# A change to a kernel

A Trainium2 kernel in raw Bass. Each change is traced through the code before it is run; then its result is given, and at the end why.

## The inputs

From the reference program:

~~~python
kernel_name = 'mk_vit_tower_postln_d2_tok_img768_r4_590d81'
~~~

The reference program's inputs, by name, type and shape:

~~~text
x: float32 [32, 96, 96, 3]
L0_tok_W_proj: float32 [768, 192]
L0_tok_b_proj: float32 [192]
L0_tok_cls_token: float32 [1, 1, 192]
L0_tok_pos_embedding: float32 [37, 192]
L0_attn_U_Q: float32 [96, 192]
L0_attn_V_Q: float32 [192, 96]
L0_attn_U_K: float32 [96, 192]
L0_attn_V_K: float32 [192, 96]
L0_attn_U_V: float32 [96, 192]
L0_attn_V_V: float32 [192, 96]
L0_attn_bias_q: float32 [192]
L0_attn_bias_k: float32 [192]
L0_attn_bias_v: float32 [192]
L0_attn_M_U: float32 [16, 64]
L0_attn_M_V: float32 [64, 16]
L0_ffn_slots: float32 [64, 192]
L0_ffn_scale: float32 [64]
L0_ffn_fc1_weight: float32 [64, 192, 768]
L0_ffn_fc1_bias: float32 [64, 768]
L0_ffn_fc2_weight: float32 [64, 768, 192]
L0_ffn_fc2_bias: float32 [64, 192]
L0_ffn_norm_weight: float32 [192]
L1_attn_Wq: float32 [192, 384]
L1_attn_Wk: float32 [192, 384]
L1_attn_Wv: float32 [192, 192]
L1_attn_lambda_p: float32 [12, 1, 1]
L1_attn_Wo: float32 [192, 192]
L1_attn_bo: float32 [192]
L1_ffn_P: float32 [8, 192, 16]
L1_ffn_C: float32 [8, 64, 16]
L1_ffn_W1: float32 [8, 64, 16, 32]
L1_ffn_b1: float32 [8, 64, 32]
L1_ffn_W2: float32 [8, 64, 32, 16]
L1_ffn_b2: float32 [8, 64, 16]
L1_ffn_G1: float32 [128, 64]
L1_ffn_g1b: float32 [64]
L1_ffn_G2: float32 [64, 192]
L1_ffn_g2b: float32 [192]
~~~

## The kernel

This version passes the check below. Parts that the changes do not touch are left out, as marked.

~~~python
from contextlib import ExitStack
import concourse.bass as bass
from concourse import mybir
B, T, D = 32, 37, 192
NPATCH = T - 1
PD = 768
PC = PD // 128
NH, HD = 12, 16
HH = NH // 2
FH = D // 2
R0 = 96
RM = 64
SLOTS = 64
HID = 768
HC = HID // 128
PAIRS = B // 2
QP = 4
QB = 2 * QP
QUADS = PAIRS // QP
QT = QB * T
ROWS = 64 + T
GS = 4
GROUPS = SLOTS // GS
TOK = B * T
SEG, SR, SM, SH, SK, SG = 8, 16, 64, 32, 4, 64
CH = SM * SH // 128
TC = 396
TP = 3 * TC
TT = 10
TZ = TT * 128
PARTS = 3
ZR = 6 * SR + PARTS
# ... lines 33 to 35 left out
WORK = 12400
def tower(nc, io):
# ... lines 38 to 42 left out
    ds = bass.ds
    def spread(ap, axis, n):
        ap = ap.unsqueeze(axis)
        shape = list(ap.shape)
        shape[axis] = n
        return ap.to_broadcast(shape)
    def nth(step, per, n):
        return step * per + n
    def settle(eng, s, value):
        eng.wait_ge(s, value)
        eng.sem_inc(s_settled, 1)
    with ExitStack() as ctx:
# ... lines 55 to 60 left out
        TALL, SHORT = GS * HID, GS * HID // 2
        FC2 = HC * GS * D
        KH, ZW = 2 * QB * HH * T, SEG * TP // 2
        W1_WORDS = SEG * SM * SH // 2
        W1_AT = PARTS * 4 * TZ // 2 + ZW + 2 * 128 + 2 * SG + D
        early = sb("early", [128, PC * QB * T + PC * D + KH + 2 * SLOTS * B])
        stream = sb("stream", [128, W1_AT + W1_WORDS])
        def tenant(home, rows, at, shape, dt=f32):
            n = 1
            for x in shape:
                n *= x
            words = n // (2 if dt == bf16 else 1)
            ap = home[0:rows, at:at + words]
            if dt != f32:
                ap = ap.bitcast(dt)
            names = "abcde"[:len(shape)]
            kw = {c: x for c, x in zip(names, shape)}
            return ap.rearrange(f"p ({' '.join(names)}) -> p {' '.join(names)}", **kw)
        class Tenants:
            def __init__(self, home, at=0):
                self.home, self.at = home, at
            def __call__(self, shape, dt=f32):
                ap = tenant(self.home, shape[0], self.at, shape[1:], dt)
# ... lines 84 to 86 left out
                self.at += n // (2 if dt == bf16 else 1)
                assert self.at <= self.home.shape[1], (self.at, self.home.shape)
                return ap
        patches = tenant(early, 128, 0, [PC, QB, T])
# ... lines 91 to 97 stand in the diff
        fc2 = tenant(stream, 128, 2 * (TALL + SHORT), [2, HC, GS, D])
        fc1_b = tenant(stream, GS, 2 * (TALL + SHORT + FC2), [2, HID])
        k_heads1 = tenant(stream, FH, 12 * D, [2, 2, QB, HH, T])
        w1s = tenant(stream, ZR, W1_AT, [SEG, SM * SH], bf16)
# ... lines 102 to 106 left out
        gate_parts = tenant(stream, 128, 0, [PARTS, 4, TZ], bf16)
        zs = tenant(stream, ZR, PARTS * 4 * TZ // 2, [SEG, TP], bf16)
        ws = tenant(early, PARTS * 32, 0, [2 * SEG, TP], bf16)
# ... lines 110 to 117 left out
        prep = Tenants(early, PC * QB * T + PC * D + KH)
# ... lines 119 to 129 left out
        middle = sb("middle", [128, PARTS * 4 * 64 + SM // 8 * 64])
# ... lines 131 to 135 left out
        b2s = w([128, PARTS, 4, 128], bf16)
        gate_sel = w([PARTS * 32, SM // 8, 128], bf16)
        bias_qm = sb("bias_qm", [FH, 2])
        bias_km = sb("bias_km", [FH, 2, HH])
        slots = prep([SLOTS, D])
        slot_scale = sb("slot_scale", [SLOTS, 1])
        slot_n = sb("slot_n", [SLOTS, 4])
        slot_dir = prep([SLOTS, D])
        slots_t = sb("slots_t", [FH, 2, SLOTS])
        slot_sel = sb("slot_sel", [GS, 128])
# ... lines 146 to 149 left out
        work = sb("work", [128, WORK])
        w = Tenants(work)
        v_blk = w([128, QB, HH, 2 * (HD + 1)])
# ... lines 153 to 166 left out
        shared = w.at
        H_STRIDE = 64
        h_t = w([FH, 2, QB, H_STRIDE])
        q_t = w([FH, 2, 2, QB * T])
        sq = attn2
        shifted = w([128, 2, NH, T])
        probs_t = w([128, 2, HH, ROWS])
        tok_t = w([FH, QP, 2, ROWS])
# ... lines 175 to 181 stand in the diff
        dw2 = r([128, QP, T])
        disp = r([128, QP, SLOTS])
        ce = r([128, QP, SLOTS])
        de = r([128, QP, T])
        cw = sb("cw", [128, QP, 2 * SLOTS])
        w = Tenants(work, shared)
        tall_ring = w([128, 2, GS * B])
        short_ring = w([128, 2, GS * B])
# ... lines 190 to 192 left out
        moe_end = w.at
        w = Tenants(work)
        w2 = w([128, CH, SEG, 32])
        unit_at = w.at
        act_out = w([128, 4, 416])
        gated = w([128, 8, 416])
        unit_end = w.at
        z = w([128, TZ])
        mlp_out = w([128, 2, 416])
        left_a = w([128, SEG * SM])
        gate_t = w([128, SEG * SM])
# ... lines 204 to 207 left out
        w = Tenants(work, unit_at)
        z_parts = w([128, PARTS, TP], bf16)
        z_left = tenant(work, 128, unit_end + TZ, [TP])
        scored_b = w([128, 2, SEG, SM + SK])
        gate_e_b = w([128, SEG * SM])
        gate_b = w([128, SEG * SM])
        left_b = w([128, SEG * SM])
        top8_b = w([128, SEG, 8])
        top4_b = w([128, SEG, 8])
        top_e_b = w([128, SEG, SK])
        gate_sum_b = w([128, 2, SEG])
        assert w.at <= unit_end
        w = Tenants(early)
        scored_c = w([128, 2, SEG, SM + SK])
        gate_e_c = w([128, SEG * SM])
        gate_c = w([128, SEG * SM])
        left_c = w([128, SEG * SM])
        top8_c = w([128, SEG, 8])
        top4_c = w([128, SEG, 8])
        top_e_c = w([128, SEG, SK])
        gate_sum_c = w([128, 2, SEG])
        scored = [tenant(rowc[:, :, :].rearrange("p a d -> p (a d)"), 128, 0, [2, SEG, SM + SK]), scored_b, scored_c]
        gate_e = [tenant(cw[:, :, :].rearrange("p j s -> p (j s)"), 128, 0, [SEG * SM]), gate_e_b, gate_e_c]
        gate = [tenant(early, 128, SEG * TP + SEG * SM, [SEG * SM]), gate_b, gate_c]
        gate_left = [left_a, left_b, left_c]
        top8, top4 = [top8_a, top8_b, top8_c], [top4_a, top4_b, top4_c]
        top_e, gate_sum = [top_e_a, top_e_b, top_e_c], [gate_sum_a, gate_sum_b, gate_sum_c]
        w = Tenants(early)
        y2 = w([128, PAIRS, D])
        x3_t = w([FH, 2, B, T])
        comb_r = w([128, QP, ROWS])
        P = ctx.enter_context(nc.psum_tensor("P", [128, 8, 512], f32))
# ... lines 240 to 251 left out
        s_consts = sem("s_consts_set")
# ... lines 253 to 265 left out
        s_xp = sem("s_xn_pairs")
# ... lines 267 to 286 left out
        def pe_turn(pe, L, it, src, ready, per, past=0):
            for j in range(QP):
                pe.wait_ge(ready, nth(it, per, past * per + j + 1))
                for kc in range(2):
                    at = ((j % 2) * 2 + kc) * 128
                    mm = pe.transpose(P[0:FH, 4 + j // 2, at:at + ROWS],
# ... lines 293 to 295 left out
        def take_turned(eng, copy, L, it, g, dst):
            eng.wait_ge(L["h_turned"], nth(it, 2, g + 1))
            src = P[0:FH, 4 + g, :].rearrange("p (j k e r) -> p j k e r", j=2, k=2, e=2)
            for j in range(2):
                copy(dst[:, :, 4 * g + 2 * j:4 * g + 2 * j + 2, 0:T], src[:, j, :, :, 0:T]).then_inc(L["h_t"], 1)
        def pe_qk(pe, L, it, which, w_q, w_k):
            pe.wait_ge(L["h_t"], nth(it, QP, QP))
            for m in which:
                for w, at, made in ((w_q, 4 * m, "q_made"), (w_k, 4 * m + 2, "k_made")):
                    for mc in range(2):
                        for kc in range(2):
                            mm = pe.matmul(P[0:FH, at + mc, 0:QT], w[:, kc, m * D + mc * FH:m * D + (mc + 1) * FH],
                                           h_t[:, kc, :, 0:T], start=(kc == 0), stop=(kc == 1))
                        mm.then_inc(L[made], 1)
# ... lines 310 to 315 left out
        def pe_v(pe, L, it, maps, w_v):
# ... lines 317 to 319 left out
            for b in range(QB):
                for e in range(2):
                    for kc in range(2):
                        mm = pe.matmul(P[64 * e:64 * e + T, v_bank(maps) + b // 4, (b % 4) * FH:(b % 4 + 1) * FH],
                                       h_t[:, kc, b, 0:T], w_v[:, kc, e * FH:(e + 1) * FH],
                                       start=(kc == 0), stop=(kc == 1), skip_group_check=True)
                if b % 4 == 3:
                    mm.then_inc(L["v_made"], 1)
        def pe_scores(pe, L, it, maps, u, k_heads):
# ... lines 329 to 335 left out
            for e in range(2):
                b = 2 * j + e
                for mc in range(2):
                    mm = pe.matmul(P[64 * e:64 * e + T, u % 2, mc * HH * T:(mc + 1) * HH * T],
                                   q_t[:, m, mc, b * T:(b + 1) * T], k_heads[:, m, mc, b, :, :],
                                   start=True, stop=True, skip_group_check=True)
# ... lines 342 to 352 left out
        def pe_mix(pe, L, it, maps, u):
# ... lines 354 to 359 left out
            for e in range(2):
                for hp in range(HH):
                    w2 = 2 * (HD + 1)
                    mm = pe.matmul(P[64 * e:64 * e + T, mix_bank(maps, u), hp * w2:(hp + 1) * w2],
                                   probs_t[0:ROWS, u % 2, hp, 64 * e:64 * e + T], v_blk[0:ROWS, 2 * j + e, hp, :],
                                   start=True, stop=True, skip_group_check=True)
            mm.then_inc(L["mixed"], 1)
        def pe_attention(pe, L, it, maps, k_heads, after_first=None, before_turn=None, beside_mix=None):
# ... lines 368 to 403 left out
        def dve_v(dve, L, it, maps, bias):
            for half in range(2):
                dve.wait_ge(L["v_made"], nth(it, 2, half + 1))
                for e in range(2):
                    rows = slice(64 * e, 64 * e + T)
                    src = P[rows, v_bank(maps) + half, 0:4 * FH].rearrange("p (b h d) -> p b h d", b=4, d=HD)
                    dst = v_blk[rows, 4 * half:4 * half + 4, :, e * (HD + 1):e * (HD + 1) + HD]
# ... lines 411 to 416 left out
        def dve_softmax(dve, L, it, maps, u):
# ... lines 418 to 423 left out
            dve.tensor_tensor(shifted[0:ROWS, u % 2, :, :], src, spread(row_max[0:ROWS, u % 2, :], 2, T),
                              ALU.subtract).then_inc(L["shifted"], 1)
# ... lines 426 to 435 left out
        def act_attention(act, L, it, maps, after_first=None):
# ... lines 437 to 444 left out
        def dve_norm(dve, L, it, maps, u):
# ... lines 446 to 461 left out
            dve.tensor_tensor(out, o[:, :, 0:HD], spread(by, 2, HD), ALU.mult).then_inc(L["normed"], 1)
            if m:
                dve.wait_ge(L["normed"], nth(it, U, u + 1))
                dve.tensor_tensor(attn[0:ROWS, j, :], attn[0:ROWS, j, :], attn2[0:ROWS, j % 2, :],
                                  ALU.subtract).then_inc(L["mapped"], 1)
        def dve_attention(dve, L, it, maps, between=None):
# ... lines 468 to 475 left out
        def pe_turn_rows(pe, it, src, ready, turned, bank):
            for j in range(QP):
                pe.wait_ge(ready, nth(it, QP, j + 1))
                for kc in range(2):
                    at = ((j % 2) * 2 + kc) * ROWS
# ... lines 481 to 499 left out
        def ln_scale(dve, L, it, src, dst):
            dve.wait_ge(L["rstd"], nth(it, 1, 1))
            for j in range(QP):
                dve.tensor_scalar(dst[0:ROWS, j, :], src[0:ROWS, j, :], mv[0:ROWS, j, 0:1], rstd[0:ROWS, j:j + 1],
                                  ALU.subtract, ALU.mult).then_inc(L["h_out"], 1)
# ... lines 505 to 558 left out
        s_zc = sem("s_z_taken")
        s_zp = sem("s_z_split_steps")
# ... lines 561 to 576 left out
        s_g0 = sem("s_gate_first_part")
        s_g1 = sem("s_gate_second_part")
        s_g2 = sem("s_gate_third_part")
        s_gl = sem("s_gate_rest")
        s_ws = sem("s_gate_parts_stacked")
# ... lines 582 to 604 left out
        def moe_sync(sp):
# ... lines 606 to 609 left out
            def gather(groups, at, to):
                for u in range(2):
                    sp.wait_ge(s_yd[u], 16 + 16 * (groups // 2))
                for e in range(2):
                    sp.dma_start(y2[64 * e + at:64 * e + to, :, :],
                                 y_dram.rearrange("s (p e) d -> e s p d", e=2)[e, at:to]).then_inc(s_y2, 16)
# ... lines 616 to 624 left out
            for dst, name in ((w_q1, "w_q1"), (w_k1, "w_k1"), (w_v1, "w_v1"), (w_o1, "w_o1")):
                sp.dma_start(dst, io[name]).then_inc(s_late, 16)
            gather(GROUPS - 4, 0, SLOTS - 4 * GS)
            for g in (GROUPS - 2, GROUPS - 1):
                store(g)
            gather(GROUPS, SLOTS - 4 * GS, SLOTS)
            for dst, name in ((z_proj, "z_proj"), (out1_w, "out1_w"), (out2_w, "out2_w"),
                              (score_w, "score_w")):
                sp.dma_start(dst, io[name]).then_inc(s_late2, 16)
            sp.wait_ge(s_split_out, 16 * 5)
            w1v = w1_dram.rearrange("n (s r) c -> n r s c", r=SR)
            for k, part in enumerate((0, 0, 0, 1, 1, 2)):
                sp.dma_start(w1s[SR * k:SR * (k + 1), :, :], w1v[part]).then_inc(s_w1s, 16)
            b1v = b1_dram.rearrange("n (o s a) c -> n o s (a c)", o=1, s=SEG)
            for part in range(PARTS):
                sp.dma_start(w1s[6 * SR + part:6 * SR + part + 1, :, :], b1v[part]).then_inc(s_w1s, 16)
        def moe_pe(pe):
            def first(it, u):
                pe.wait_ge(s_fc1_b[u], nth(it, 16, 16))
                for n in range(2):
                    pe.matmul(P[:, 2 * u + n, 0:HID // 2], slot_sel[:, :], fc1_b[:, u, n * (HID // 2):(n + 1) * (HID // 2)],
                              start=True, stop=False, skip_group_check=True)
                pe.wait_ge(s_yr, nth(it, 6, 3 * u + 3))
                pe.wait_ge(s_fc1[u], nth(it, 16, 16))
                for n in range(2):
                    for j in range(GS):
                        pe.matmul(P[32 * j:32 * j + B, 2 * u + n, 0:HID // 2], tall_ring[:, u, B * j:B * (j + 1)],
                                  fc1_tall[:, u, j, n * (HID // 2):(n + 1) * (HID // 2)],
                                  start=False, stop=False, skip_group_check=True)
                pe.wait_ge(s_fc1_short[u], nth(it, 16, 16))
                for n in range(2):
                    for j in range(GS):
                        mm = pe.matmul(P[32 * j:32 * j + B, 2 * u + n, 0:HID // 2], short_ring[:, u, B * j:B * (j + 1)],
                                       fc1_short[:, u, j % 2, n * (HID // 2):(n + 1) * (HID // 2)],
                                       start=False, stop=True, skip_group_check=True)
                mm.then_inc(s_hid, 1)
            def second(it, u):
# ... lines 662 to 667 left out
                pe.matmul(P[:, 6 + u, 0:D], slot_sel[:, :], fc2_b[:, u, :],
                          start=True, stop=False, skip_group_check=True)
                pe.wait_ge(s_ht, nth(it, 2, u + 1))
                for c in range(HC):
                    for j in range(GS):
                        mm = pe.matmul(P[32 * j:32 * j + B, 6 + u, 0:D], hidden_t[:, u, c, B * j:B * (j + 1)],
                                       fc2[:, u, c, j, :], start=False, stop=(c == HC - 1), skip_group_check=True)
# ... lines 675 to 684 left out
        def moe_act(act):
            act.wait_ge(s_yt, 2 + 2 * QUADS)
            def stage(it, u):
                act.copy(tall_ring[:, u, :],
# ... lines 689 to 695 stand in the diff
                act.activation(hidden[:, u, :, :], P[:, 2 * u:2 * u + 2, 0:HID // 2], ACT.Gelu).then_inc(s_act, 1)
            stage(0, 0)
            stage(0, 1)
            with act.Fori(0, GROUPS // 2 - 1) as it:
# ... lines 700 to 713 left out
        def split_pool(pool):
            def parts(rows, cols, out, base):
                src, left = split_in[0:rows, 0:cols], split_left[0:rows, 0:cols]
                pool.tensor_copy(out[:, 0, :], src).then_inc(s_split, 1)
                pool.wait_ge(s_split, base + 1)
                pool.tensor_tensor(left, src, out[:, 0, :], ALU.subtract).then_inc(s_split, 1)
# ... lines 720 to 722 left out
                pool.tensor_tensor(out[:, 2, :], left, out[:, 1, :], ALU.subtract).then_inc(s_split, 1)
# ... lines 724 to 740 left out
            for n in range(2):
                pool.dma_start(split_in[0:PARTS * 32, :], io["gate_sel"][:, n]).then_inc(s_split_in, 16)
                pool.wait_ge(s_split_in, 16 * (7 + n))
                pool.tensor_copy(gate_sel[:, 4 * n:4 * n + 4, :].rearrange("p c m -> p (c m)"),
                                 split_in[0:PARTS * 32, :]).then_inc(s_split, 1)
                pool.wait_ge(s_split, 25 + n)
        MIX = NH * (HD + 1)
        def steps(eng, step):
            step(0, True, False)
            with eng.Fori(1, QUADS - 1) as it:
                step(it, False, False)
            step(QUADS - 1, False, True)
        def l1_pe(pe):
            def combine(quad, j):
                pe.wait_ge(s_cr, nth(quad, 1, 1))
                pe.matmul(P[0:ROWS, 2 + j % 2, MIX:MIX + D], comb_r[:, j, :],
                          y2[:, ds(quad * QP + j, 1), :].rearrange("p a d -> p (a d)"),
                          start=True, stop=True, skip_group_check=True).then_inc(s_mix, 1)
            def turn_x3(quad):
                for j in range(QP):
                    pe.wait_ge(LO["h_out"], nth(quad, QP, j + 1))
                    for kc in range(2):
                        at = ((j % 2) * 2 + kc) * 128
                        mm = pe.transpose(P[0:FH, 4 + j // 2, at:at + ROWS], h_out[0:ROWS, j, kc * FH:(kc + 1) * FH],
# ... lines 765 to 767 left out
            def step(it, first, last):
# ... lines 769 to 781 left out
                for j in range(QP):
                    pe.wait_ge(s_att, nth(it, 2, j // 2 + 1))
                    for kc in range(2):
                        mm = pe.matmul(P[0:ROWS, 4 + j // 2, (j % 2) * D:(j % 2 + 1) * D], tok_t[:, j, kc, :], w_o1[:, kc, :],
                                       start=(kc == 0), stop=(kc == 1), skip_group_check=True)
# ... lines 787 to 798 left out
        def l1_dve(dve):
            def combined(quad, j):
                dve.wait_ge(s_mix, nth(quad, QP, j + 1))
                dve.tensor_tensor(xn[0:ROWS, j:j + 1, :], P[0:ROWS, 2 + j % 2, MIX:MIX + D].unsqueeze(1),
                                  h1_all[0:ROWS, ds(quad * QP + j, 1), :], ALU.add).then_inc(L0["resid"], 1)
# ... lines 804 to 806 left out
            def step(it, first, last):
# ... lines 808 to 810 left out
                def with_bias():
                    if not first:
                        dve.wait_ge(s_h3, it)
                    dve.tensor_tensor(h_out[0:ROWS, :, :], h_in[0:ROWS, :, :], spread(rowc[0:ROWS, 4, :], 1, QP),
# ... lines 815 to 843 left out
        def take_x3(eng, copy, quad, g):
            eng.wait_ge(LO["h_turned"], nth(quad, 2, g + 1))
            src = P[0:FH, 4 + g, :].rearrange("p (j k e r) -> p j k e r", j=2, k=2, e=2)
            for j in range(2):
                copy(x3_t[:, :, ds(quad * QB + (4 * g + 2 * j), 2), :], src[:, j, :, :, 0:T]).then_inc(LO["h_t"], 1)
        def l1_act(act):
            def step(it, first, last):
                act_q(act, L1, it, 2, (1,), None, k_heads1)
                act_attention(act, L1, it, 2, None if first else lambda: take_x3(act, act.copy, it - 1, 0))
                if not last:
                    take_turned(act, act.copy, L1, it + 1, 0, h_t)
# ... lines 855 to 858 left out
            take_turned(act, act.copy, L1, 0, 0, h_t)
            act_q(act, L1, 0, 2, (0,), None, k_heads1)
            steps(act, step)
            take_x3(act, act.copy, QUADS - 1, 0)
        def l1_pool(pool):
            def stage(quad):
                pool.tensor_copy(comb_r[:, :, :], combine_all[:, ds(quad * QP, QP), :]).then_inc(s_cr, 1)
            def step(it, first, last):
# ... lines 867 to 872 left out
                pool.tensor_tensor(h3_all[0:ROWS, ds(it * QP, QP), :], h_out[0:ROWS, :, :],
                                   spread(rowc[0:ROWS, 5, :], 1, QP), ALU.add).then_inc(s_h3, 1)
# ... lines 875 to 882 left out
        def prep_pe(pe):
# ... lines 884 to 899 left out
            for kc in range(2):
                pe.transpose(P[0:FH, 5, kc * SLOTS:(kc + 1) * SLOTS], slot_dir[:, kc * FH:(kc + 1) * FH],
                             ident[0:SLOTS, 0:SLOTS])
                mm = pe.transpose(P[0:FH, 5, 128 + kc * T:128 + (kc + 1) * T], embed_add[0:T, kc * FH:(kc + 1) * FH],
                                  ident[0:T, 0:T])
            mm.then_inc(s_prep_pe, 1)
        def prep_dve(dve):
            dve.memset(P[:, :, :], 0.0).then_inc(s_psum0, 1)
            dve.memset(negh[:, :], -0.5).then_inc(s_consts, 1)
# ... lines 909 to 915 stand in the diff
            dve.wait_ge(s_small, SMALL)
            dve.tensor_reduce(pair_rows[:, :], ident[:, :].rearrange("p (q a) -> p a q", a=2), AX,
                              ALU.add).then_inc(s_prep_misc, 1)
            dve.tensor_tensor(embed_add[:, :], rowc[:, 0, :], rowc[:, 1, :], ALU.add).then_inc(s_prep_misc, 1)
            dve.tensor_tensor(bias_km[:, :, :], spread(bias_qk[:, 1, :], 2, HH), spread(hmask[:, :], 1, 2),
# ... lines 921 to 937 left out
            dve.tensor_copy(embed_add_t[:, :, :], P[0:FH, 5, 128:128 + 2 * T].rearrange("p (k t) -> p k t", k=2)).then_inc(s_prep_misc, 1)
            dve.memset(h_t[:, :, :, :], 0.0).then_inc(s_prep_misc, 1)
            dve.tensor_copy(slots_t[:, :, :], P[0:FH, 5, 0:2 * SLOTS].rearrange("p (k s) -> p k s", k=2)).then_inc(s_prep_misc, 1)
# ... lines 941 to 947 stand in the diff
        def embed(pe, q):
            pe.wait_ge(s_patches, 16 * (q + 1))
            for mc in range(2):
                embed_half(pe, q, mc)
        def embed_half(pe, q, mc):
            for c in range(PC):
                mm = pe.matmul(P[0:FH, embed_bank(q, mc), 0:QT], w_patch[:, c, mc * FH:(mc + 1) * FH],
                               patches[:, c, :, :], start=(c == 0), stop=(c == PC - 1))
            mm.then_inc(s_emb, 1)
        def embed_bank(q, mc):
# ... lines 958 to 964 stand in the diff
                    pe.wait_ge(L0["normed"], QP * q)
                pe_qk(pe, L0, q, (0,), w_q0, w_k0)
                if q >= 1:
# ... lines 968 to 978 left out
            def tok_rows(q):
                for j in range(QP):
                    pe.wait_ge(s_tok, QP * q + j + 1)
                    for kc in range(2):
                        at = ((j % 2) * 2 + kc) * ROWS
                        mm = pe.transpose(P[0:FH, 3 + 3 * (j // 2), at:at + ROWS], tok[0:ROWS, j, kc * FH:(kc + 1) * FH],
# ... lines 985 to 987 left out
            def logits(q):
                for j in range(QP):
                    pe.wait_ge(s_tokt, 2 * q + j // 2 + 1)
                    for kc in range(2):
# ... lines 992 to 1003 stand in the diff
                for j in range(QP):
                    for e in range(2):
                        r = slice(64 * e, 64 * e + SLOTS)
                        mm = pe.matmul(P[64 * e:64 * e + T, 3, j * SLOTS:(j + 1) * SLOTS], dw[r, j, :], ident[r, r],
                                       start=True, stop=True, skip_group_check=True)
# ... lines 1009 to 1012 left out
            def slot_inputs(q):
                pe.wait_ge(s_dt, q + 1)
                pe.wait_ge(s_xp, q + 1)
# ... lines 1016 to 1018 left out
                for e in range(2):
                    rows = slice(64 * e, 64 * e + T)
                    for j in range(QP):
# ... lines 1022 to 1032 stand in the diff
                    pe.wait_ge(s_patches, 16 * (q + 1))
                    pe.wait_ge(L0["v_ready"], 4 * q)
                    if q >= 2:
                        pe.wait_ge(s_tokt, 2 * (q - 1))
# ... lines 1037 to 1078 left out
        def crossed(row):
            return row.rearrange("t (r k) -> t k r", k=2)
        def by_half(row):
            return row.rearrange("t (k r) -> t k r", k=2)
# ... lines 1083 to 1089 stand in the diff
        def h_first(q):
            return h1_all[:, q * QP:(q + 1) * QP, :]
        def l0_dve(dve):
            dve.wait_ge(s_prep_misc, PREP_MISC)
            def embedded(q, mc):
# ... lines 1095 to 1098 left out
                dve.tensor_tensor(h_t[:, mc, :, 0:T], P[0:FH, embed_bank(q, mc), 0:QT].rearrange("p (b t) -> p b t", t=T),
                                  spread(embed_add_t[:, mc, :], 1, QB), ALU.add).then_inc(L0["h_t"], 2)
# ... lines 1101 to 1103 left out
            def shares(q):
                lg = P[0:ROWS, 7, 0:QP * SLOTS].rearrange("p (j s) -> p j s", j=QP)
                lt = P[:, 7, QP * SLOTS:QP * SLOTS + QP * T].rearrange("p (j t) -> p j t", j=QP)
                dve.wait_ge(s_lg, q + 1)
                dve.wait_ge(s_lt, q + 1)
                dve.tensor_reduce(rmx[0:ROWS, 0, :], lg, AX, ALU.max).then_inc(s_cd, 1)
                dve.tensor_reduce(rmx[:, 3, :], lt, AX, ALU.max).then_inc(s_cd, 1)
                dve.wait_ge(s_cd, 11 * q + 1)
                dve.tensor_tensor(cw2[0:ROWS, :, :], lg, spread(rmx[0:ROWS, 0, :], 2, SLOTS), ALU.subtract).then_inc(s_cd, 1)
                dve.wait_ge(s_cd, 11 * q + 2)
                dve.tensor_tensor(dw2[:, :, :], lt, spread(rmx[:, 3, :], 2, T), ALU.subtract).then_inc(s_cd, 1)
            def weights(q):
# ... lines 1116 to 1127 left out
                for e in range(2):
                    r = slice(64 * e, 64 * e + T)
                    dve.tensor_tensor(cw[r, :, e * SLOTS:(e + 1) * SLOTS], ce[r, :, :], spread(rmx[r, 2, :], 2, SLOTS),
                                      ALU.mult).then_inc(s_cd, 1)
                dve.wait_ge(s_cd, 11 * q + 8)
                dve.tensor_tensor(dw[:, :, :], de[:, :, :], spread(rmx[:, 5, :], 2, T), ALU.mult).then_inc(s_cd, 1)
            def dispatch(q):
# ... lines 1135 to 1137 left out
                dve.tensor_copy(disp[0:ROWS, :, :], P[0:ROWS, 3, 0:QP * SLOTS].rearrange("p (j s) -> p j s", j=QP)).then_inc(s_dt, 1)
            def mixed(q, j):
# ... lines 1140 to 1151 left out
                x = xn_q[q % 2]
                dve.scalar_tensor_tensor(crossed(x[0:ROWS, j, :]), by_half(attn[0:ROWS, j, :]), mv[0:ROWS, j, 0:1],
                                         by_half(rowc[0:ROWS, 2, :]), ALU.subtract, ALU.mult).then_inc(s_xw, 1)
# ... lines 1155 to 1157 left out
            def tokens(q):
                x = xn_q[q % 2]
# ... lines 1160 to 1174 left out
            for q in range(QUADS):
# ... lines 1176 to 1179 left out
                if q:
                    shares(q - 1)
# ... lines 1182 to 1197 left out
            shares(QUADS - 1)
            weights(QUADS - 1)
            dispatch(QUADS - 1)
            dve.wait_ge(s_y, 2 * QUADS - 1)
# ... lines 1202 to 1208 stand in the diff
                    act.wait_ge(L0["h_turned"], 2 * q + g + 1)
                    act.copy(h_first(q)[0:ROWS, 2 * g:2 * g + 2, :].rearrange("p j d -> p (j d)"),
                             P[0:ROWS, 4 + g, 0:2 * D]).then_inc(s_hin, 1)
            def rows(q):
                for g in range(2):
                    act.wait_ge(s_tokp, 2 * q + g + 1)
                    act.copy(tok_t[:, 2 * g:2 * g + 2, :, :].rearrange("p j k t -> p (j k t)"),
# ... lines 1216 to 1221 left out
            def combine_rows(q):
                act.wait_ge(s_cp, q + 1)
                act.copy(combine_all[:, q * QP:(q + 1) * QP, :],
                         P[:, 7, 0:QP * ROWS].rearrange("p (j t) -> p j t", j=QP)).then_inc(s_ct, 1)
            def slot_rows(q):
                if q + 1 < QUADS:
                    act.wait_ge(s_y, 2 * q + 1)
                    take_y(act.copy, q, 0)
                act.wait_ge(s_y, 2 * q + 2)
                take_y(act.copy, q, 1)
            front(0)
            for q in range(QUADS):
                act_exp(act, L0, q, 1, 0)
                if q:
                    rows(q - 1)
# ... lines 1237 to 1250 left out
            rows(QUADS - 1)
# ... lines 1252 to 1254 left out
        def l0_pool(pool):
            for q in range(QUADS):
# ... lines 1257 to 1262 left out
                pool.tensor_tensor(norms[0:ROWS, 2:4, :], norms[0:ROWS, 0:2, :], spread(negh[0:ROWS, :], 1, 2),
# ... lines 1264 to 1272 left out
                pool.tensor_tensor(small[0:ROWS, 4, :], small[0:ROWS, 3, :], negh[0:ROWS, :], ALU.pow).then_inc(s_tn, 1)
                for j in range(QP):
                    pool.tensor_scalar(h1_all[0:ROWS, q * QP + j, :], attn[0:ROWS, j, :], mv[0:ROWS, j, 0:1],
                                       norms[0:ROWS, 2, j:j + 1], ALU.subtract, ALU.mult).then_inc(L0["h_out"], 1)
# ... lines 1277 to 1284 stand in the diff
            sp.sem_inc(s_yt, 2)
            sp.sem_inc(LO["h_t"], QP)
            for u in range(2):
                sp.sem_inc(s_yd[u], 16)
            for dst, name in SMALL_LOADS:
                sp.dma_start(dst[:], io[name]).then_inc(s_small, 16)
            moe_sync_first(sp)
            for q in range(1, QUADS):
# ... lines 1293 to 1299 stand in the diff
        AHEAD = 2
        STACKED = 16 * 4 * PARTS
        FIRST = 3
        WIDE = [384, 384, 416]
        FROM = [0, 384, 768]
        def part_of(c):
            return slice(FROM[c], FROM[c] + WIDE[c])
        PRODUCTS = [(0, 0), (0, 1), (1, 0), (0, 2), (1, 1), (2, 0)]
        BEGINS = {3: 0, 4: 24, 5: 74, 6: 98, 7: NU + 18, 8: NU + 42, 9: NU + 74}
        def beside(n, at):
            for t, begin in BEGINS.items():
                if n == begin + at:
                    return t
        def kit(t):
            return t if t < FIRST else 0
        def score_bank(t):
            return 3 + t if t < FIRST else gate_bank(t)
        def gate_bank(t):
            return (6, 7, 3)[t] if t < FIRST else 7 if t in (3, 4, 7, 8) else 6
        def mlp_sync(sp):
# ... lines 1320 to 1322 left out
            sp.wait_ge(s_zp, SPLIT)
            sp.dma_start(z_dram.rearrange("n p t -> p n t"), z_parts[:, :, :]).then_inc(s_zd, 16)
            sp.wait_ge(s_zd, 16)
            zv = z_dram.rearrange("n (s r) t -> n r s t", r=SR)
            for k, part in enumerate((0, 1, 2, 0, 1, 0)):
                sp.dma_start(zs[SR * k:SR * (k + 1), :, :], zv[part]).then_inc(s_zs, 16)
            for n in range(3):
# ... lines 1330 to 1342 stand in the diff
            pe.wait_ge(LO["h_t"], QP + QP * QUADS)
            pe.wait_ge(s_late2, 16 * 4)
            for n, (at, cols) in enumerate(CHUNKS):
                for kc in range(2):
                    mm = pe.matmul(P[:, n, 0:cols], z_proj[:, kc, :],
                                   x3_t[:, kc, :, :].rearrange("p b t -> p (b t)")[:, at:at + cols],
                                   start=(kc == 0), stop=(kc == 1))
                mm.then_inc(s_z, 1)
            def scores(t):
                if t < FIRST:
                    pe.wait_ge(s_zc, min(3, -(-(t + 1) * 128 // TC)))
                elif t in (4, 6, 8):
                    pe.wait_ge(s_gq, t - FIRST)
# ... lines 1356 to 1369 left out
            def hidden_rows(n):
# ... lines 1371 to 1374 left out
                pe.matmul(P[:, n % 3, 0:WIDE[c]], w1s[:, seg, (hh * (CH // 2) + i) * 128:(hh * (CH // 2) + i + 1) * 128],
                          zs[:, seg, part_of(c)], start=True, stop=True).then_inc(s_u1, 1)
            def gate_rows(n):
                c, sq, hh, i, j = UNITS[n]
                if n % NU == 0:
                    pe.wait_ge(s_ws, (c + 1) * STACKED)
                if n >= 3:
                    pe.wait_ge(s_ug, n - 2)
                pe.matmul(P[:, 3 + n % 3, 0:WIDE[c]], gate_sel[:, i, :], ws[:, 2 * (4 * sq + j) + hh, part_of(c)],
                          start=True, stop=True).then_inc(s_bc, 1)
            def last_bias(c, sq):
# ... lines 1386 to 1391 left out
                for sg in (2 * sq, 2 * sq + 1):
                    for k, (g, b) in enumerate(PRODUCTS):
                        pe.matmul(P[:, 6 + sq, 0:WIDE[c]], b2s[:, b, sg, :], gate_parts[:, g, sg, part_of(c)],
                                  start=(sg == 2 * sq and k == 0), stop=False, skip_group_check=True)
            def expert_out(n):
# ... lines 1397 to 1399 left out
                pe.matmul(P[32 * j:32 * j + 32, 6 + sq, 0:WIDE[c]], w2[:, hh * (CH // 2) + i, seg, :], gated[:, n % 8, 0:WIDE[c]],
                          start=False, stop=(hh == 1 and i == CH // 2 - 1), skip_group_check=True).then_inc(s_u2, 1)
# ... lines 1402 to 1406 left out
            for t in range(FIRST):
                scores(t)
            for t in range(FIRST):
# ... lines 1410 to 1437 left out
        def mlp_act(act):
            act.wait_ge(LO["h_out"], QP * QUADS)
            for n, (at, cols) in enumerate(CHUNKS):
                act.wait_ge(s_z, n + 1)
                act.copy(z[:, at:at + cols], P[:, n, 0:cols]).then_inc(s_zc, 1)
            act.wait_ge(s_h3, QUADS)
            act.wait_ge(s_zb, 1)
            def take_scores(t):
                act.wait_ge(s_sc, t + 1)
                if t >= FIRST:
                    act.wait_ge(s_rp, t)
                    act.wait_ge(s_sh, t)
                act.copy(scored[kit(t)][:, 0, :, 0:SM],
                         P[:, score_bank(t), :].rearrange("p (s m) -> p s m", m=SM)).then_inc(s_sr, 1)
# ... lines 1452 to 1457 left out
            def first_part(t):
                act.wait_ge(s_gt, t + 1)
                act.copy(gate_parts[:, 0, :, columns(t)],
                         P[:, gate_bank(t), :].rearrange("p (s t) -> p s t", s=4)).then_inc(s_g0, 1)
            def second_part(t):
                act.wait_ge(s_gl, t + 1)
                act.copy(gate_parts[:, 1, :, columns(t)],
                         gate_left[kit(t)][:, :].rearrange("p (s t) -> p s t", s=4)).then_inc(s_g1, 1)
            def take_gates(t):
                act.wait_ge(s_gt, t + 1)
                act.wait_ge(s_g2, t)
                act.copy(gate_t[:, :], P[:, gate_bank(t), :]).then_inc(s_gq, 1)
            def take_sum(c, sq):
                act.wait_ge(s_u2, c * NU + (sq + 1) * (NU // 2))
                act.copy(mlp_out[:, sq, 0:WIDE[c]], P[:, 6 + sq, 0:WIDE[c]]).then_inc(s_ac, 1)
            def out_rows(c):
                act.wait_ge(s_o1, c + 1)
                act.activation(out_t[:, part_of(c)], P[0:SG, 7, 0:WIDE[c]], ACT.Gelu_apprx_tanh,
# ... lines 1476 to 1491 stand in the diff
                if n >= 4:
                    act.wait_ge(s_ug, n - 3)
                cols = WIDE[n // NU]
                act.activation(act_out[:, n % 4, 0:cols], P[:, n % 3, 0:cols], ACT.Gelu_apprx_tanh).then_inc(s_ua, 1)
# ... lines 1496 to 1512 left out
        def mlp_dve(dve):
            dve.wait_ge(LO["h_out"], QP * QUADS)
            dve.memset(z[:, TOK:TZ], 0.0).then_inc(s_zb, 1)
            dve.wait_ge(LO["h_t"], QP + QP * QUADS)
            dve.wait_ge(s_h3, QUADS)
            for u in range(FIRST):
                dve.memset(scored[u][:, 0, :, SM:SM + SK], LOW).then_inc(s_zb, 1)
                dve.memset(top4[u][:, :, SK:2 * SK], LOW).then_inc(s_zb, 1)
            dve.wait_ge(s_zb, 7)
            def largest(t, a, b):
                u = kit(t)
                if a == 0:
                    dve.wait_ge(s_sr, t + 1)
                    if t >= FIRST:
                        dve.wait_ge(s_sh, t)
                for s in range(a, b):
                    mx = dve.max(top8[u][:, s, :], scored[u][:, 0, s, 0:SM])
                if b == SEG:
                    mx.then_inc(s_mx, 1)
            def four(t):
# ... lines 1533 to 1535 left out
                dve.tensor_tensor(top_e[u][:, :, :], top8[u][:, :, 0:SK], top8[u][:, :, 0:1].to_broadcast([128, SEG, SK]),
                                  ALU.subtract).then_inc(s_t4, 1)
# ... lines 1538 to 1545 left out
            def shares(t):
                u = kit(t)
                dve.wait_ge(s_ge, 2 * t + 1)
                dve.tensor_reduce(gate_sum[u][:, 0, :], top_e[u][:, :, :], AX, ALU.add).then_inc(s_gs, 1)
                dve.wait_ge(s_gs, 2 * t + 1)
                dve.reciprocal(gate_sum[u][:, 1, :], gate_sum[u][:, 0, :]).then_inc(s_gs, 1)
            def select(t):
                u = kit(t)
                dve.wait_ge(s_gn, t + 1)
                dve.wait_ge(s_rp, t + 1)
                if t >= FIRST:
                    dve.wait_ge(s_gt, t)
                dve.scalar_tensor_tensor(gate[u][:, :].rearrange("p (s m) -> p s m", m=SM), scored[u][:, 1, :, 0:SM], LOW,
                                         gate_e[u][:, :].rearrange("p (s m) -> p s m", m=SM),
                                         ALU.is_equal, ALU.mult).then_inc(s_gate, 1)
            def rest(t):
                dve.wait_ge(s_g0, t + 1)
                dve.tensor_tensor(gate_left[kit(t)][:, :].rearrange("p (s t) -> p s t", s=4),
                                  P[:, gate_bank(t), :].rearrange("p (s t) -> p s t", s=4),
                                  gate_parts[:, 0, :, columns(t)], ALU.subtract).then_inc(s_gl, 1)
            def top(t):
# ... lines 1567 to 1582 stand in the diff
                dve.wait_ge(s_ua, n + 1)
                dve.wait_ge(s_bc, n + 1)
                if n >= 8:
                    dve.wait_ge(s_u2, n - 7)
                cols = WIDE[n // NU]
                dve.tensor_tensor(gated[:, n % 8, 0:cols], act_out[:, n % 4, 0:cols], P[:, 3 + n % 3, 0:cols],
# ... lines 1589 to 1601 left out
                if t:
                    shares(t)
                t = beside(n, 19)
                if t:
                    select(t)
        def mlp_pool(pool):
            def shifted_scores(t):
                u = kit(t)
                pool.wait_ge(s_mx, t + 1)
                if t >= FIRST:
                    pool.wait_ge(s_gate, t)
                pool.tensor_tensor(gate_e[u][:, :].rearrange("p (s m) -> p s m", m=SM), scored[u][:, 0, :, 0:SM],
                                   top8[u][:, :, 0:1].to_broadcast([128, SEG, SM]), ALU.subtract).then_inc(s_sh, 1)
            def scaled(t):
# ... lines 1616 to 1618 left out
                pool.tensor_tensor(gate_e[u][:, :].rearrange("p (s m) -> p s m", m=SM),
                                   gate_e[u][:, :].rearrange("p (s m) -> p s m", m=SM),
                                   spread(gate_sum[u][:, 1, :], 2, SM), ALU.mult).then_inc(s_gn, 1)
            def third_part(t):
                pool.wait_ge(s_g1, t + 1)
                if t >= FIRST:
                    pool.wait_ge(s_gl, t + 1)
                pool.tensor_tensor(gate_parts[:, 2, :, columns(t)], gate_left[kit(t)][:, :].rearrange("p (s t) -> p s t", s=4),
                                   gate_parts[:, 1, :, columns(t)], ALU.subtract).then_inc(s_g2, 1)
            def parts(t):
                g = gate_t[:, :].rearrange("p (s t) -> p s t", s=4)
                pool.wait_ge(s_gq, t + 1 - FIRST)
                pool.tensor_copy(gate_parts[:, 0, :, columns(t)], g).then_inc(s_g0, 1)
                pool.wait_ge(s_g0, t + 1)
                left = gate_left[kit(t)][:, :].rearrange("p (s t) -> p s t", s=4)
                pool.tensor_tensor(left, g, gate_parts[:, 0, :, columns(t)], ALU.subtract).then_inc(s_gl, 1)
                pool.wait_ge(s_gl, t + 1)
                pool.tensor_copy(gate_parts[:, 1, :, columns(t)], left).then_inc(s_g1, 1)
                third_part(t)
            for t in range(FIRST):
                shifted_scores(t)
            for t in range(FIRST):
                scaled(t)
            for t in range(FIRST):
                third_part(t)
            for t in range(FIRST, TT):
# ... lines 1645 to 1648 left out
        def last_pe(pe):
            for q in range(QUADS):
# ... lines 1651 to 1654 left out
                for j in range(QP):
                    for e in range(2):
                        b = q * QB + 2 * j + e
                        mm = pe.matmul(P[64 * e:64 * e + T, 2 + 2 * (q % 2) + j // 2, (j % 2) * D:(j % 2 + 1) * D],
                                       out_t[:, b * T:(b + 1) * T], out2_w[:, :], start=True, stop=True,
                                       skip_group_check=True)
# ... lines 1661 to 1824 left out
~~~

## The check

Each version is built for the chip and then run in the instruction-level simulator with its race detector on. The run must end, and the outputs must be finite and agree with the reference within bounds. A version can fail by a data race, a semaphore race, a deadlock, NaN or inf, wrong values, a read of memory that it has not written, or a refusal by the build. The simulator fills memory that was never written with NaN and refuses most reads of bytes that still belong to an earlier tile.

## Change 1, to the kernel above

~~~diff
--- before.py
+++ after.py
@@ -91,7 +91,7 @@
         w_patch = tenant(early, 128, PC * QB * T, [PC, D])
         k_heads0 = tenant(early, FH, PC * QB * T + PC * D, [1, 2, QB, HH, T])
         y_tall = tenant(early, 128, PC * QB * T + PC * D + KH, [SLOTS, B])
-        y_short = tenant(early, 128, PC * QB * T + PC * D + KH + SLOTS * B, [SLOTS // 2, B])
+        y_short = tenant(early, 128, PC * QB * T + PC * D + KH + SLOTS * B, [SLOTS, B])
         fc1_tall = tenant(stream, 128, 0, [2, GS, HID])
         fc1_short = tenant(stream, 128, 2 * TALL, [2, GS // 2, HID])
         pair_rows = sb("pair_rows", [128, 2])
@@ -175,7 +175,7 @@
         xn = w([128, QP, D])
         tok = h_out
         xn_q = [xn, h_in]
-        xn_pair = tenant(work, 128, shared + 2 * QB * H_STRIDE + 2 * QT, [QP, 130])
+        xn_pair = tenant(work, 128, shared + 2 * QB * H_STRIDE + 2 * QT, [QP, 128])
         r = Tenants(stream, 2 * (TALL + SHORT + FC2 + HID))
         cw2 = r([128, QP, SLOTS])
         dw = r([128, QP, T])
@@ -689,7 +689,7 @@
                          y_tall[:, ds(it * 2 * GS + u * GS, GS), :].rearrange("p s b -> p (s b)")).then_inc(s_yr, 1)
                 for a in range(2):
                     act.activation(short_ring[:, u, a * 2 * B:(a + 1) * 2 * B],
-                                   y_short[:, ds(it * GS + u * (GS // 2), GS // 2), :].rearrange("p s b -> p (s b)"),
+                                   y_short[:, ds(it * 2 * GS + u * GS + a * (GS // 2), GS // 2), :].rearrange("p s b -> p (s b)"),
                                    ACT.Copy, scale=pair_rows[:, a:a + 1]).then_inc(s_yr, 1)
             def active(it, u):
                 act.wait_ge(s_hid, nth(it, 2, u + 1))
@@ -909,7 +909,6 @@
             dve.memset(v_blk[:, :, :, :], 0.0).then_inc(s_vz, 1)
             dve.memset(cw[:, :, :], 0.0).then_inc(s_consts, 1)
             dve.memset(probs[:, :, :, :, :], 0.0).then_inc(s_consts, 1)
-            dve.memset(xn_pair[:, :, :], 0.0).then_inc(s_consts, 1)
             dve.wait_ge(s_vz, 1)
             dve.memset(v_blk[0:T, :, :, HD:HD + 1], 1.0).then_inc(s_consts, 1)
             dve.memset(v_blk[64:64 + T, :, :, 2 * HD + 1:2 * HD + 2], 1.0).then_inc(s_consts, 1)
@@ -941,7 +940,7 @@
         PREP_MISC = 10
         def prep_pool(pool):
             pool.wait_ge(s_slot, 1)
-            pool.wait_ge(s_consts, 6)
+            pool.wait_ge(s_consts, 5)
             pool.tensor_scalar(slot_n[:, 1:2], slot_n[:, 0:1], TINY, None, ALU.max).then_inc(s_prep_pool, 1)
             pool.wait_ge(s_prep_pool, 1)
             pool.tensor_tensor(slot_n[:, 2:3], slot_n[:, 1:2], negh[0:SLOTS, 0:1], ALU.pow).then_inc(s_prep_pool, 1)
@@ -958,7 +957,7 @@
             return 2 + mc if q == 0 else 6
         def l0_pe(pe):
             pe.wait_ge(s_prep_misc, PREP_MISC)
-            pe.wait_ge(s_consts, 6)
+            pe.wait_ge(s_consts, 5)
             def front(q):
                 if q >= 1:
                     pe.wait_ge(L0["shifted"], QP * q)
@@ -992,12 +991,11 @@
                         mm = pe.matmul(P[0:ROWS, 7, j * SLOTS:(j + 1) * SLOTS], tok_t[:, j, kc, :], slots_t[:, kc, :],
                                        start=(kc == 0), stop=(kc == 1), skip_group_check=True)
                 mm.then_inc(s_lg, 1)
-                for j in range(QP):
-                    for e in range(2):
-                        for kc in range(2):
-                            mm = pe.matmul(P[64 * e:64 * e + SLOTS, 7, QP * SLOTS + j * T:QP * SLOTS + (j + 1) * T], slots_t[:, kc, :],
-                                           tok_t[:, j, kc, 64 * e:64 * e + T],
-                                           start=(kc == 0), stop=(kc == 1), skip_group_check=True)
+                for e in range(2):
+                    for kc in range(2):
+                        mm = pe.matmul(P[64 * e:64 * e + SLOTS, 7, QP * SLOTS:QP * SLOTS + QP * T], slots_t[:, kc, :],
+                                       tok_t[:, :, kc, 64 * e:64 * e + T],
+                                       start=(kc == 0), stop=(kc == 1), skip_group_check=True)
                 mm.then_inc(s_lt, 1)
             def turn_weights(q):
                 pe.wait_ge(s_cd, 11 * q + 11)
@@ -1022,11 +1020,9 @@
                         pe.matmul(P[:, y_bank(e), j * SLOTS:(j + 1) * SLOTS], xn_q[q % 2][rows, j, 0:128],
                                   disp[rows, j, :], start=True, stop=True, skip_group_check=True)
                     for j in range(QP):
-                        at = QP * SLOTS + j * (SLOTS // 2)
-                        for a in range(2):
-                            mm = pe.matmul(P[:, y_bank(e), at:at + SLOTS // 2], xn_pair[rows, j, 1 - a:129 - a],
-                                           disp[rows, j, :].rearrange("t (g a s) -> t a g s", a=2, s=2)[:, a],
-                                           start=(a == 0), stop=(a == 1), skip_group_check=True)
+                        at = (QP + j) * SLOTS
+                        mm = pe.matmul(P[:, y_bank(e), at:at + SLOTS], xn_pair[rows, j, :], disp[rows, j, :],
+                                       start=True, stop=True, skip_group_check=True)
                     mm.then_inc(s_y, 1)
             def next_half(q, mc):
                 if mc == 0:
@@ -1083,7 +1079,7 @@
         def y_bank(e):
             return 7 - e
         def take_y(copy, q, e):
-            for y, at, n in ((y_tall, 0, SLOTS), (y_short, QP * SLOTS, SLOTS // 2)):
+            for y, at, n in ((y_tall, 0, SLOTS), (y_short, QP * SLOTS, SLOTS)):
                 dst = y[:, :, q * QB:(q + 1) * QB].rearrange("p s (j e) -> p e j s", e=2)[:, e]
                 ins = copy(dst, P[:, y_bank(e), at:at + QP * n].rearrange("p (j s) -> p j s", j=QP))
             ins.then_inc(s_yt, 1)
@@ -1202,7 +1198,7 @@
             take_y(dve.tensor_copy, QUADS - 1, 0)
         def l0_act(act):
             act.wait_ge(s_prep_misc, PREP_MISC)
-            act.wait_ge(s_consts, 6)
+            act.wait_ge(s_consts, 5)
             def front(q):
                 act_q(act, L0, q, 1, (0,), bias_qm, k_heads0)
                 for g in range(2):
@@ -1277,8 +1273,8 @@
                 settle(pool, s_xn, QP * q + QP)
                 if q:
                     settle(pool, s_y, 2 * q)
-                pool.tensor_copy(xn_pair[0:ROWS, :, 1:129].rearrange("p j (r a) -> p j r a", a=2)[:, :, :, 0],
-                                 xn_q[q % 2][0:ROWS, :, 128:D]).then_inc(s_xp, 1)
+                pool.tensor_copy(xn_pair[0:ROWS, :, :].rearrange("p j (r a) -> p j r a", a=2),
+                                 spread(xn_q[q % 2][0:ROWS, :, 128:D], 3, 2)).then_inc(s_xp, 1)
         def l0_sync(sp):
             sp.dma_start(w_patch[:, :, :], io["w_patch"]).then_inc(s_wpatch, 16)
             sp.dma_start(patches[:, :, :, :], io["patches"][0]).then_inc(s_patches, 16)
@@ -1293,7 +1289,7 @@
                 sp.wait_ge(s_emb, 2 * q)
                 sp.dma_start(patches[:, :, :, :], io["patches"][q]).then_inc(s_patches, 16)
         CHUNKS = [(n * TC, min(TC, TOK - n * TC)) for n in range(3)]
-        SPLIT = 4
+        SPLIT = 12
         UNITS = [(c, sq, hh, i, j) for c in range(3) for sq in range(2) for hh in range(2) for i in range(CH // 2)
                  for j in range(4)]
         NU = len(UNITS) // 3
@@ -1330,13 +1326,16 @@
                 if n:
                     sp.wait_ge(s_ws, n * STACKED)
                 tiles = -(-(FROM[n] + WIDE[n]) // 128)
-                sp.wait_ge(s_g1, tiles)
-                sp.wait_ge(s_g2, tiles)
-                for part in range(PARTS):
-                    for q in range(4):
-                        dst = ws[32 * part:32 * (part + 1), :, part_of(n)]
-                        sp.dma_start(dst.rearrange("p (s q) t -> p q s t", q=4)[:, q],
-                                     gate_parts[32 * q:32 * (q + 1), part, :, part_of(n)]).then_inc(s_ws, 16)
+                for part, made in enumerate((s_g0, s_g1, s_g2)):
+                    if (n, part) == (0, 1):
+                        continue
+                    sp.wait_ge(made, tiles)
+                    stage_gates(sp, n, part)
+        def stage_gates(eng, n, part):
+            for q in range(4):
+                dst = ws[32 * part:32 * (part + 1), :, part_of(n)]
+                eng.dma_start(dst.rearrange("p (s q) t -> p q s t", q=4)[:, q],
+                              gate_parts[32 * q:32 * (q + 1), part, :, part_of(n)]).then_inc(s_ws, 16)
         def columns(t):
             return slice(t * 128, (t + 1) * 128)
         def mlp_pe(pe):
@@ -1476,16 +1475,14 @@
                                bias=out1_b[:, 0:1]).then_inc(s_ot, 1)
             for t in range(FIRST):
                 take_scores(t)
-            act.wait_ge(s_zc, 3)
-            act.copy(z_parts[:, 0, :], z[:, 0:TP]).then_inc(s_zp, 1)
             exps(0)
-            act.wait_ge(s_zp, 2)
-            act.copy(z_parts[:, 1, :], z_left[:, :]).then_inc(s_zp, 1)
             exps(1)
             exps(2)
             for t in range(FIRST):
                 first_part(t)
                 second_part(t)
+            act.wait_ge(s_g1, FIRST)
+            stage_gates(act, 0, 1)
             act.wait_ge(s_g2, FIRST)
             for n in range(3 * NU):
                 act.wait_ge(s_u1, n + 1)
@@ -1567,16 +1564,28 @@
                 largest(t, 0, SEG)
                 four(t)
                 mark(t, 0, SEG)
+            def split_z(n):
+                at, cols = CHUNKS[n]
+                here = slice(at, at + cols)
+                dve.wait_ge(s_zc, n + 1)
+                dve.tensor_copy(z_parts[:, 0, here], z[:, here]).then_inc(s_zp, 1)
+                dve.wait_ge(s_zp, 4 * n + 1)
+                dve.tensor_tensor(z_left[:, here], z[:, here], z_parts[:, 0, here], ALU.subtract).then_inc(s_zp, 1)
+                dve.wait_ge(s_zp, 4 * n + 2)
+                dve.tensor_copy(z_parts[:, 1, here], z_left[:, here]).then_inc(s_zp, 1)
+                dve.wait_ge(s_zp, 4 * n + 3)
+                dve.tensor_tensor(z_parts[:, 2, here], z_left[:, here], z_parts[:, 1, here], ALU.subtract).then_inc(s_zp, 1)
+            for n in range(3):
+                split_z(n)
             top(0)
-            dve.wait_ge(s_zp, 1)
-            dve.tensor_tensor(z_left[:, :], z[:, 0:TP], z_parts[:, 0, :], ALU.subtract).then_inc(s_zp, 1)
             top(1)
+            shares(0)
             top(2)
-            dve.wait_ge(s_zp, 3)
-            dve.tensor_tensor(z_parts[:, 2, :], z_left[:, :], z_parts[:, 1, :], ALU.subtract).then_inc(s_zp, 1)
-            for t in range(FIRST):
-                shares(t)
-                select(t)
+            shares(1)
+            select(0)
+            shares(2)
+            select(1)
+            select(2)
             for t in range(FIRST):
                 rest(t)
             for n in range(3 * NU):
~~~

### Trace

1. Hunks in order.
- `y_short` grows from 32 to 64 slots per image. `xn_pair` shrinks from 130 to 128 columns.
- The `short_ring` source index changes.
- The `xn_pair` memset goes, and three waits on `s_consts` drop from 6 to 5.
- The transposed logits in bank 7 become one matmul group per `e`.
- The short `y` product covers columns 256 to 512 of banks 7 and 6. `take_y` follows it.
- Pool writes `xn_pair` duplicated.
- `SPLIT` goes from 4 to 12. `mlp_sync` waits per part, and `stage_gates` is also issued from act for (0, 1).
- Act loses the z copies. DVE gains `split_z`, and `shares`/`select` are interleaved.

2. Space of `y_short`. `early` holds 1776 + 1152 + 3552 + 4096 = 10576 words. `y_tall` starts at 6480 and `y_short` at 8528. With 2048 words `y_short` ends at 10576, exactly the end. `y2`, `x3_t` and `comb_r` end at 3072 + 2368 + 404 = 5844, so they stay clear. The extent of the left-out `prep` tenants is not shown.

3. Is the short product the same value? Pool now writes x[128+r] to columns 2r and 2r+1. Partition 2r+a of `y_short` therefore holds x[128+r] for every slot. `scale=pair_rows[:, a:a + 1]` keeps parity a. The index `it * 2 * GS + u * GS + a * (GS // 2)` gives slots 0,1 and 2,3 for it=0, u=0, and 4,5 and 6,7 for u=1. For it=1, u=1, a=1 it gives 14,15. That agrees with `fc1_short[:, u, j % 2]`. The values agree.

4. Does anything read `xn_pair` unwritten? Pool fills rows 0:101 and all 128 columns. PE reads rows 0:37 and 64:101 after `s_xp`. Reuse is held by `settle(pool, s_y, 2 * q)`. The counted memsets are negh, cw, probs and two of `v_blk`, which makes 5. The three printed waits say 5.

5. Bank columns: `(QP + j) * SLOTS` with j=3 is 448, ending at 512, which fits one bank. In the logits, `tok_t[:, :, kc, 64e:64e+T]` has 4 × 37 = 148 columns, and the output is 256:404. `start=(kc == 0)` clears bits only. The `lg` data in the bank is finished and keeps its values, because the Trainium skill's PSUM page says that `first_mm` clears `has_written` bits, not data.

6. `split_z`: `CHUNKS` are (0,396), (396,396), (792,392). Each makes four increments, at 1..4, 5..8 and 9..12. The waits 4n+1, 4n+2 and 4n+3 match, and `SPLIT = 12` is reached. Coverage ends at 1184 while `z_parts` is TP = 1188 wide, and the z DMA takes `z_parts[:, :, :]`. The last four columns of each part are not written under this name. Are they consumed? `part_of(2)` is 768:1184, so no matmul reads them. The bytes lie in `work` at words 4688, 5282 and 5876 and the word after each. Which earlier tenants wrote them on all 128 partitions depends on the left-out value of `shared`. This stays a possible fault, not a shown one.

7. `z_left` covers words 10368..11556 of `work` and overlaps `left_a` at 11200..11712. `rest(0)` comes later on DVE, after `split_z(2)` has its last `z_left` read in the queue, and after waits that the earlier steps' results pass through act and Pool. No trouble shows here.

8. Interleaved DVE order: top(0), top(1), shares(0), top(2), shares(1), select(0), shares(2), select(1), select(2). Could it deadlock? `select(0)` waits `s_gn` 1. Pool reaches `scaled(0)` only after `shifted_scores(2)`, which waits `s_mx` 3 from top(2). Top(2) is issued before `select(0)`, so there is no cycle. `s_gs` still rises in the order 1..6.

9. Gate staging: the total of `s_ws` per n is 3 × 4 × 16 = 192 = `STACKED`. For n=0 sp gives parts 0 and 2 and act gives part 1. Both consumers wait for the full multiple, so the sum is sound.

10. Now the destination. `ws` is `tenant(early, PARTS * 32, 0, [2 * SEG, TP], bf16)`, which starts at word 0 of `early` with 594 words per index. The third gate kit also starts at `w = Tenants(early)`: scored_c 0..1088, gate_e_c 1088..1600, gate_c 1600..2112, left_c 2112..2624. `stage_gates(sp, 0, 0)` writes partitions 0..31, columns 0:384, which is 192 words at 594k. For k=4 this is 2376..2568, inside `left_c`. With `q=4`, k=4 is s=1, q=0, so the first of the four DMAs writes it.

11. What orders this DMA with the users of `left_c`? For n=0, `tiles` is 3. The removed lines waited `s_g1` ≥ 3 and `s_g2` ≥ 3 before every part. `s_g2` reaches 3 only after Pool's `third_part(2)` has read `gate_left[2]`. The new loop waits `s_g0` ≥ 3 for part 0. `s_g0` reaches 3 when act finishes `first_part(2)`.

12. `rest(2)` on DVE has `dve.wait_ge(s_g0, t + 1)`, also 3, and then writes `gate_left[kit(2)]`, which is `left_c`, on all 128 partitions. Act's `second_part(2)` reads it after `s_gl` 3. Pool's `third_part(2)` reads it after `s_g1` 3. The sp DMA and the DVE write are both released by the same event, and nothing joins them. The other sp waits, `s_zp` 12 and `s_zd` 16, concern z and do not reach `rest(2)`. The z round trip may delay the DMA in time, but a delay is not an order.

13. Part 1 from act repeats this. After `act.wait_ge(s_g1, FIRST)` it writes `ws[32:64]` at the same words, while Pool's `third_part(2)` starts on the same `s_g1` 3 and reads `left_c` on partitions 32..63. Only part 2, behind `s_g2` 3, is ordered. `gate_c` (k=3, 1782..1974) is safe, since `s_gt` 3 precedes `first_part(2)`.

14. Weighing. The arithmetic of layer 0 and the counts hold. Two places have an unordered access to `left_c`: sp against DVE, act and Pool, and act's DMA against Pool. Both lack an order on every schedule. The unwritten tail of `z_parts` is only possible, as earlier tenants may have filled it. The forecast is a data race between the early gate staging into `ws` and the third kit's `left_c`.

Verdict before the run: it fails with a data race (chance of passing: 7 in 100).

### Result

The version read memory that it had not written, or went out of bounds.

~~~text
RuntimeError: Attempt to read data for sbuf tensor work (id: 28) accessed memory that's partially uninitialized
~~~

## Trying a fix

Step 6: `work` (id 28) holds `z_parts`; `split_z` leaves columns 1184 to 1187 unwritten, yet the z DMA reads all 1188. The message names no columns. The last slice needs width `TC`. Steps 10 to 13 show a hidden race on `left_c`, so `gate_left[2]` also moves.

~~~diff
--- before.py
+++ after.py
@@ -230,5 +230,5 @@
         gate_e = [tenant(cw[:, :, :].rearrange("p j s -> p (j s)"), 128, 0, [SEG * SM]), gate_e_b, gate_e_c]
         gate = [tenant(early, 128, SEG * TP + SEG * SM, [SEG * SM]), gate_b, gate_c]
-        gate_left = [left_a, left_b, left_c]
+        gate_left = [left_a, left_b, gate_t]
         top8, top4 = [top8_a, top8_b, top8_c], [top4_a, top4_b, top4_c]
         top_e, gate_sum = [top_e_a, top_e_b, top_e_c], [gate_sum_a, gate_sum_b, gate_sum_c]
@@ -1566,6 +1566,5 @@
                 mark(t, 0, SEG)
             def split_z(n):
-                at, cols = CHUNKS[n]
-                here = slice(at, at + cols)
+                here = slice(n * TC, (n + 1) * TC)
                 dve.wait_ge(s_zc, n + 1)
                 dve.tensor_copy(z_parts[:, 0, here], z[:, here]).then_inc(s_zp, 1)
~~~

Three slices of 396 cover 1188; `z` beyond `TOK` is zeroed, and DVE waits `s_zb` 7 first. The twelve `s_zp` counts stay. `gate_t` at 11712 lies past `z_left`, and `take_gates` first writes it only after `s_g2` 3, behind every use of the third rest. The early staging then meets no live `left_c`. The remaining risk is a conflict in left-out lines, or another read of unwritten `work`; a pass is more likely than not. Chance of passing: 82 in 100.

The patched version passed the check.

The pass bears out the patch as a whole, which was not run on a chip. The full-width slices cure the unwritten read. No run tested the move of `gate_left[2]` alone, so the race rests on the printed waits. Both parts of the change stay, the early staging and the interleaved order. The patch adds no wait. `left_c` is still defined, but no printed line of the patched version uses it.

## Why change 1 failed

The deciding rule is the stated check: the simulator fills unwritten memory with NaN, and a DMA's read of such SBUF bytes fails, used or not. Before the change, `act.copy(z_parts[:, 0, :], z[:, 0:TP])` and its companions wrote the full width, with the padding from `dve.memset(z[:, TOK:TZ], 0.0)`.

On a chip this gap does no harm by the printed code. `hidden_rows` reads `zs` through `part_of(c)`, which ends at 768 + 416 = 1184, so the stray columns are copied and never used (not run).

The trace in hindsight. Step 6 computed the gap and its words correctly, then let it go as "a possible fault, not a shown one", because earlier tenants might have written those bytes. Nothing printed supported that, while the removed full-width `z[:, 0:TP]` copies showed what the DMA had relied on.

Step 14 then ranked it last. The printed order on sp puts `sp.dma_start(z_dram.rearrange("n p t -> p n t"), z_parts[:, :, :])` and `sp.wait_ge(s_zd, 16)` ahead of every `stage_gates(sp, n, part)`. The read is therefore issued before sp's racing DMA; only act's staging is free of that order.

The race of steps 10 to 13 recounts correctly and no printed wait closes it, but no run reported it. The patched version keeps the early staging and takes the third `gate_left` away from `ws`. It now shares `gate_t`, which `take_gates` writes only for tiles from 3 on. Act reaches that after `act.wait_ge(s_g2, FIRST)`, and so after Pool's `third_part(2)` has read the rest.

To carry over. When whole-tile writes are replaced by chunked ones, compare the last chunk's end with the full extent of each later read, padding included, and place that read in its queue before ranking another fault ahead of it.
